# A change to a kernel

A Trainium2 kernel in raw Bass. Each change is traced through the code before it is run; then its result is given, and at the end why.

## The inputs

From the reference program:

~~~python
kernel_name = 'mk_flamingo_gated_d1_seqx_r8_5dbd93'
~~~

The reference program's inputs, by name, type and shape:

~~~text
x: float32 [8, 128, 256]
ctx_2048: float32 [8, 128, 256]
g_xattn: float32 [1]
g_ffn: float32 [1]
L0_xattn_ssm_kernel: float32 [16, 256]
L0_xattn_D: float32 [16]
L0_ffn_w_norm: float32 [256]
L0_ffn_w_router: float32 [256, 32]
L0_ffn_w_gate: float32 [32, 256, 176]
L0_ffn_w_up: float32 [32, 256, 176]
L0_ffn_w_down: float32 [32, 176, 256]
L0_ffn_sw_gate: float32 [256, 704]
L0_ffn_sw_up: float32 [256, 704]
L0_ffn_sw_down: float32 [704, 256]
L0_ffn_w_shared_gate: float32 [256, 1]
~~~

## The kernel

This version passes the check below. Parts that the changes do not touch are left out, as marked.

~~~python
import concourse.bass as bass
from concourse import mybir
from contextlib import ExitStack
F32, F32R, BF16, I32, U32 = mybir.dt.float32, mybir.dt.float32r, mybir.dt.bfloat16, mybir.dt.int32, mybir.dt.uint32
ALU, ACT, AX = mybir.AluOpType, mybir.ActivationFunctionType, mybir.AxisListType
def build(nc, x, ctx, g_xattn, g_ffn, ker, skip, w_norm, w_router, w_gate, w_up, w_down, sw_gate, sw_up,
          sw_down, w_sgate, out, filt_dram, slots_dram, yexp_dram):
    B, P, L = x.shape
    NHEAD = ker.shape[0]
    HD = P // NHEAD
    E, D, F = w_gate.shape
    FS = sw_gate.shape[1]
    TOPK, CAP = 4, 128
    EPS_LN, EPS_RMS = 1e-5, 1e-6
    GB = 2
    G = B // GB
    NB = L // P
    GC = NHEAD * GB * HD
    QH = 4
    UNITS = NB * NHEAD // QH
    HALF = F // 2
    NS = FS // F
    NR = E + 1
    RW, RX = 4, 2
    UN = 2 * RW
    FIRST = 6
    FILL = 2
    ZROWS = E * CAP // P
    SKIP_ROW = 8192.0
    with ExitStack() as es:
        sb = lambda name, shape, dt=F32: es.enter_context(nc.sbuf_tensor(name, shape, dt))
        sem = lambda name: es.enter_context(nc.semaphore(name))
        bank = [es.enter_context(nc.psum_tensor(f"bank{i}", [P, 512], F32)) for i in range(8)]
        ident = sb("ident", [P, P])
        before = sb("before", [P, P], BF16)
# ... lines 36 to 40 left out
        tanh_g = sb("tanh_g", [P, 2])
# ... lines 42 to 68 left out
        arg = sb("arg", [P, B, NR + TOPK])
        onehot = sb("onehot", [P, GB, TOPK, E])
        chosen = sb("chosen", [P, B, E], BF16)
        pick = sb("pick", [P, GB, TOPK, E])
        rowf, dropf = (sb(n, [P, GB, TOPK]) for n in ("rowf", "dropf"))
        pos, posc, kept, wtmp = (sb(n, [P, B, TOPK]) for n in ("pos", "posc", "kept", "wtmp"))
        sumr, rsum, den, rden = (sb(n, [P, B]) for n in ("sumr", "rsum", "den", "rden"))
        row_put = sb("row_put", [P, B * TOPK], I32)
        row_get = sb("row_get", [P, B * TOPK], I32)
        w_tok = sb("w_tok", [P, B, TOPK])
        w_sh = sb("w_sh", [P, B])
# ... lines 80 to 84 left out
        wdn = sb("wdn", [HALF, 2 * RW, 2, D])
        act_g = sb("act_g", [P, 2, F])
        act_u = sb("act_u", [P, 2, F])
        ex = arg
        with ExitStack() as first_use:
            early = lambda name, shape: first_use.enter_context(nc.sbuf_tensor(name, shape, F32))
# ... lines 91 to 101 left out
        ye = toep_flat[:, 2 * RX * D:4 * RX * D].rearrange("p (n d) -> p n d", d=D)
        aT = toep_flat[0:HALF, 4 * RX * D + 4 * P:4 * RX * D + 8 * P].rearrange("p (u c t) -> p u c t", u=2, c=2)
        back = kv[:].rearrange("p g m h n -> p (g m h n)")[:, 0:B * TOPK * D].rearrange("p (t k d) -> p t k d", t=B, k=TOPK)
        def sems(names):
            return [sem(n) for n in names.split()]
        in_filt, in_gates, in_small, in_shared, filt_out, slots_zeroed, rows_put, out_done = sems(
# ... lines 108 to 117 left out
        dve_step, ve_ready, sd_ready, rq_ready, rev_ready, q_ready, t_in, t_out = sems(
            "dve_step ve_ready sd_ready rq_ready rev_ready q_ready t_in t_out")
        kv_ready, kv0_ready, unit_done, unit_read, oT_ready, oT_out = sems("kv_ready kv0_ready unit_done unit_read oT_ready oT_out")
        rv_ask, rv_got, norm_ready, gain_ready, z_ready, base_ready, xnT_out, xnT_ready, logits_done, arg_ready, ex_ready = sems(
            "rv_ask rv_got norm_ready gain_ready z_ready base_ready xnT_out xnT_ready logits_done arg_ready ex_ready")
        chosen_ready, rank_done, route_ready = sems("chosen_ready rank_done route_ready")
        xt_done, x_hi, x_lo, w_hi, w_lo, gu_done, silu_done, a_ready, at_done, at_ready, dn_done, y_ready = sems(
            "xt_done x_hi x_lo w_hi w_lo gu_done silu_done a_ready at_done at_ready dn_done y_ready")
        xs_hi_ready, xs_ready, sgu_done, ssilu_done, sa_ready, sat_done, sat_hi, sat_ready, sdn_done, sy_read = sems(
            "xs_hi_ready xs_ready sgu_done ssilu_done sa_ready sat_done sat_hi sat_ready sdn_done sy_read")
        added, tile_ready = sems("added tile_ready")
        B_OUT = bank[2]
        B_XT = bank[7]
        B_LOG = B_RANK = bank[3]
        UB = [bank[6], bank[0], bank[1], bank[4], bank[5]]
        MORE = UNITS * G // 2
        unit_bank = lambda v: UB[1 + v % 4] if v < MORE else UB[(v - MORE) % 5]
        last_user = lambda v: v - 4 if v < MORE else v - 5
        prep_bank = lambda g, n: bank[2 + 4 * (g % 2) + n]
        def after(eng, semaphore, count, least):
            if not isinstance(count, int) or count >= least:
                eng.wait_ge(semaphore, count)
        block = es.enter_context(nc.Block())
        def w_load(eng, pair, slot):
            two = lambda w: w.rearrange("(n e) r f -> n e r f", e=2)[bass.ds(pair, 1)].rearrange(
                "n e (p c) f -> p (n e) (c f)", c=2)
            eng.dma_start(wgu[:, 2 * slot:2 * slot + 2, 0].rearrange("p e c f -> p e (c f)"), two(w_gate)).then_inc(in_w[slot], 16)
            eng.dma_start(wgu[:, 2 * slot:2 * slot + 2, 1].rearrange("p e c f -> p e (c f)"), two(w_up)).then_inc(in_w[slot], 16)
            eng.dma_start(wdn[:, 2 * slot:2 * slot + 2].rearrange("p e c f -> p e (c f)"), two(w_down)).then_inc(in_w[slot], 16)
# ... lines 147 to 149 left out
        def _(sp):
# ... lines 151 to 181 left out
            def load_rows(pair, slot):
                sp.dma_start(xe[:, 2 * slot:2 * slot + 2], pair_rows(slots_dram, pair)).then_inc(in_xe[slot], 16)
# ... lines 184 to 196 left out
            NP = E // 2
# ... lines 198 to 203 left out
            def store_tile(t):
                sp.dma_start(out[bass.ds(t, 1)].rearrange("o p n -> p (o n)"),
                             x_sb[:, bass.ds(t, 1)].rearrange("p o n -> p (o n)")).then_inc(out_done, 16)
# ... lines 207 to 212 left out
        def products(eng, g, hh, done):
            for m in range(NB):
                half = cT[:, g % 2, m, hh * GC // 2:(hh + 1) * GC // 2].rearrange("p (n i) -> p n i", i=HD)
                n = GC // 2 // HD
                eng.tensor_tensor(
                    kv[:, g % 2, m, hh * NHEAD // 2:(hh + 1) * NHEAD // 2].rearrange("p h (b j i) -> p (h b) j i", b=GB, j=HD),
                    half.unsqueeze(3).broadcast_to((P, n, HD, HD)),
                    half.unsqueeze(2).broadcast_to((P, n, HD, HD)), ALU.mult).then_inc(done, 1)
        @block.gpsimd
        def _(pool):
            nc.gpsimd.memset(ident[:], 0.0).then_inc(pool_step, 1)
            nc.gpsimd.memset(before[:], 0.0).then_inc(pool_step, 1)
            nc.gpsimd.memset(zeros[:], 0.0).then_inc(pool_step, 1)
            nc.gpsimd.memset(ones[:], 1.0).then_inc(consts, 1)
            pool.wait_ge(pool_step, 3)
            nc.gpsimd.affine_select(out=ident[:], in_=ident[:], compare_op=ALU.not_equal, fill=1.0, base=0,
                                    pattern=[[-1, P]], channel_multiplier=1).then_inc(consts, 1)
            nc.gpsimd.affine_select(out=before[:], in_=before[:], compare_op=ALU.is_ge, fill=1.0, base=0,
                                    pattern=[[-1, P]], channel_multiplier=1).then_inc(consts, 1)
            nc.gpsimd.iota(expert_no[:], [[1, E]], base=0, channel_multiplier=0,
                           allow_small_or_imprecise_dtypes=True).then_inc(consts, 1)
            def group_products(g, halves):
                pool.wait_ge(t_out, 4 * g + 2)
                if g >= 2:
                    pool.wait_ge(unit_done, UNITS * (g - 1))
                for hh in halves:
                    products(nc.gpsimd, g, hh, kv_ready)
            def scatter(p):
                pool.wait_ge(route_ready, p + 1)
                for b in range(GB * p, GB * (p + 1)):
                    for k in range(TOPK):
                        c = b * TOPK + k
                        nc.gpsimd.indirect_dma_start(
                            slots_dram, bass.IndirectOffsetOnAxis(ap=row_put[:, c:c + 1], axis=0), z[:, b, :], None,
                            bounds_check=E * CAP - 1, oob_is_err=False).then_inc(rows_put, 16)
            group_products(0, (1,))
            group_products(1, (0, 1))
            group_products(2, (0, 1))
            pool.wait_ge(split_hi, 1)
            nc.gpsimd.tensor_tensor(sgu[1][:].rearrange("p n c f -> p (n c f)"), sgu_raw.rearrange("p n c f -> p (n c f)"),
                                    sgu[0][:].rearrange("p n c f -> p (n c f)").bitcast(F32), ALU.subtract).then_inc(split_lo, 1)
            group_products(3, (0, 1))
            pool.wait_ge(split_hi, 2)
            nc.gpsimd.tensor_tensor(sdn[1][:].rearrange("p s c d -> p (s c d)"), sdn_raw.rearrange("p s c d -> p (s c d)"),
                                    sdn[0][:].rearrange("p s c d -> p (s c d)").bitcast(F32), ALU.subtract).then_inc(split_lo, 1)
            pool.wait_ge(slots_zeroed, 16)
            for p in range(G):
                scatter(p)
            with pool.Fori(0, E // UN) as i:
                for u in range(UN):
                    pool.wait_ge(w_hi, i * UN + (u + 1))
                    nc.gpsimd.tensor_tensor(gu_parts[1][:, u % 2].rearrange("p n c f -> p (n c f)"),
                                            wgu[:, u].rearrange("p n c f -> p (n c f)"),
                                            gu_parts[0][:, u % 2].rearrange("p n c f -> p (n c f)").bitcast(F32), ALU.subtract).then_inc(w_lo, 1)
            for n in range(RX):
                pool.wait_ge(y_out[n], 16 * (E // 2 // RX))
            for t in range(B):
                if t >= 2:
                    pool.wait_ge(in_back[t % 2], 16 * TOPK * (t // 2))
                for k in range(TOPK):
                    c = t * TOPK + k
                    nc.gpsimd.indirect_dma_start(back[:, t, k], None, yexp_dram, bass.IndirectOffsetOnAxis(
                        ap=row_get[:, c:c + 1], axis=0)).then_inc(in_back[t % 2], 16)
        @block.scalar
        def _(act):
            A = nc.scalar.activation
            act.dma_start(skip_sb[:], skip.rearrange("(h o) -> h o", o=1)).then_inc(in_filt, 16)
            def reverse(g):
                act.wait_ge(in_ctx[g], 16)
                if g >= 2:
                    act.wait_ge(t_in, 2 * (g - 2) + 1)
                A(ctx_rev[:, g % 2].rearrange("p b m t -> p (b m) t"),
                  ctx_sb[:, GB * g:GB * (g + 1)].rearrange("p b (m t) -> p (b m) t", m=NB)[:, :, ::-1], ACT.Copy).then_inc(rev_ready, 1)
            def root(n, gs):
                act.wait_ge(ve_ready, n)
                A(sd[:, gs], ve[:, gs], ACT.Sqrt).then_inc(sd_ready, 1)
            def normalise(g):
                act.wait_ge(rq_ready, 2 if g else 1)
                if g >= 2:
                    act.wait_ge(t_in, 2 * (g - 1))
                for j in range(GB):
                    b = GB * g + j
                    A(q_sb[:, g % 2, j], x_sb[:, b], ACT.Identity, bias=nbq[:, b:b + 1], scale=rq[:, b:b + 1]).then_inc(q_ready, 1)
# ... lines 296 to 333 left out
            def roots(p):
                act.wait_ge(rv_ask, 2 * (p + 1))
                A(rv_sd[:], rv_in[:], ACT.Sqrt).then_inc(rv_got, 1)
            def rows(p):
                act.wait_ge(norm_ready, p + 1)
                for j in range(GB):
                    A(z[:, GB * p + j], B_OUT[:, j * L:(j + 1) * L], ACT.Identity, bias=z_bias[:, j:j + 1],
                      scale=rv[:, 1, j:j + 1]).then_inc(z_ready, 1)
            def base(p):
                act.wait_ge(gain_ready, 2 * (p + 1))
                for j in range(GB):
                    A(x_sb[:, GB * p + j], B_OUT[:, j * L:(j + 1) * L], ACT.Identity, bias=b_bias[:, j:j + 1],
                      scale=b_scale[:, j:j + 1]).then_inc(base_ready, 1)
            def rows_T_out(p):
                act.wait_ge(xnT_out, p + 1)
                for c in range(2):
                    A(xnT[:, GB * p:GB * (p + 1), c], B_XT[:].rearrange("p (b c t) -> p b c t", b=GB, c=2)[:, :, c], ACT.Copy,
                      scale=wnc[:, c:c + 1]).then_inc(xnT_ready, 1)
            def exps():
                act.wait_ge(arg_ready, 3)
                A(ex[:], arg[:], ACT.Exp).then_inc(ex_ready, 1)
            def stage(t, u):
                after(act, sgu_done, NS * (t - 1), NS)
                A(xs[0][:, u].rearrange("p c t -> p (c t)"), xnT[:, bass.ds(t, 1)].rearrange("p o c t -> p (o c t)"),
                  ACT.Copy).then_inc(xs_hi_ready, 1)
            def sh_silu(v, u):
                act.wait_ge(sgu_done, v + 1)
                after(act, sa_ready, v - 1, 1)
                A(act_g[:, u], bank[u][:, 0:F], ACT.Silu).then_inc(ssilu_done, 1)
            def sh_aT(v, u):
                act.wait_ge(sat_done, v + 1)
                after(act, sdn_done, v - 1, 1)
                A(aS[0][:, u].rearrange("p c t -> p (c t)"), bank[4 + u][0:HALF, 0:2 * P], ACT.Copy).then_inc(sat_hi, 1)
            def ex_w(e, pair, n):
                slot = n // 2
                if n % 2 == 0:
                    act.wait_ge(in_w[slot], (pair - slot) * (48 // RW) + 48)
                after(act, gu_done, e - 1, 1)
                A(gu_parts[0][:, n % 2].rearrange("p n c f -> p (n c f)"), wgu[:, n].rearrange("p n c f -> p (n c f)"),
                  ACT.Copy).then_inc(w_hi, 1)
# ... lines 374 to 392 left out
            sh_silu(3, 1)
            base(G - 1)
            sh_aT(2, 0)
            for v in range(NS, FILL * NS):
                sh_silu(v, v % 2)
                sh_aT(v - 1, 1 - v % 2)
                if v == NS + 1:
                    stage(FILL, FILL % 2)
                if v in (NS, NS + 2):
                    ex_w((v - NS) // 2, 0, (v - NS) // 2)
            stage(FILL + 1, (FILL + 1) % 2)
            exps()
            sh_aT(FILL * NS - 1, 1)
            def ex_xT(e, u):
                act.wait_ge(xt_done, e + 1)
                after(act, gu_done, e - 1, 1)
                for c in range(2):
                    A(xT_parts[0][:, u, c], bank[2 + u][:, c * P:(c + 1) * P], ACT.Copy, scale=wnc[:, c:c + 1]).then_inc(x_hi, 1)
            def ex_silu(e, u):
                act.wait_ge(gu_done, e + 1)
                if isinstance(e, int) and e < 2:
                    act.wait_ge(sa_ready, FILL * NS)
                else:
                    act.wait_ge(a_ready, e - 1)
                A(act_g[:, u], bank[u][:, 0:F], ACT.Silu).then_inc(silu_done, 1)
            def ex_y(e, pair, n):
                act.wait_ge(dn_done, e + 1)
                slot = n // 2
                after(act, y_out[slot], (pair - slot) * (16 // RX), 1)
                A(ye[:, n], bank[6 + n % 2][:, 0:D], ACT.Copy).then_inc(y_ready, 1)
            def ex_step(t, pair, c, xt=True, gu=True, w=True, y=True):
                if xt:
                    ex_xT(t + 1, (c + 1) % 2)
                if gu:
                    ex_silu(t, c % 2)
                if w:
                    ex_w(t + 2, pair + 1, (c + 2) % UN)
                if y:
                    ex_y(t - 2, pair - 1, (c - 2) % (2 * RX))
# ... lines 432 to 437 left out
            for t in range(E - UN + FIRST, E + 2):
                ex_step(t, t // 2, t % UN, xt=t + 1 < E, gu=t < E, w=False)
                if t == E:
                    act.wait_ge(a_ready, E)
                    sh_silu(FILL * NS, 0)
            for s in range(1, NS):
                v = FILL * NS + s
                sh_silu(v, s % 2)
                sh_aT(v - 1, (s - 1) % 2)
            def sh_tile(t, par, more):
                for s in range(NS):
                    sh_silu(t * NS + s, s % 2)
                    sh_aT(t * NS + (s - 1), (s + 1) % 2)
                    if s == 0 and more:
                        stage(t + 1, 1 - par)
# ... lines 453 to 458 left out
        def _(dve):
            V = nc.vector
            steps = [0]
            def step(ins):
                steps[0] += 1
                ins.then_inc(dve_step, 1)
            def settle():
                dve.wait_ge(dve_step, steps[0])
# ... lines 467 to 470 left out
            def q_stats(g):
                dve.wait_ge(in_x[g], 16)
                for b in range(GB * g, GB * (g + 1)):
                    step(V.bn_stats(stats[:, b], x_sb[:, b]))
            def q_ask(first, last):
                gs = slice(GB * first, GB * (last + 1))
                settle()
                for b in range(gs.start, gs.stop):
                    step(V.bn_aggr(mv[:, b], stats[:, b]))
                settle()
                V.tensor_scalar(ve[:, gs], mv[:, gs, 1], EPS_LN, None, ALU.add).then_inc(ve_ready, 1)
            def q_scales(n, first, last):
                gs = slice(GB * first, GB * (last + 1))
                dve.wait_ge(sd_ready, n)
                step(V.reciprocal(rq[:, gs], sd[:, gs]))
                settle()
                V.scalar_tensor_tensor(out=nbq[:, gs], in0=mv[:, gs, 0], scalar=-1.0, in1=rq[:, gs], op0=ALU.mult,
                                       op1=ALU.mult).then_inc(rq_ready, 1)
# ... lines 489 to 501 left out
            def unit_sum(g, n):
                hq, lb = n // NB, n % NB
                v = UNITS * g + n
                dve.wait_ge(unit_read, v + 1)
                V.tensor_reduce(oT[:, g % 2, lb].rearrange("p (b n) -> p b n", b=GB)[:, :, hq * QH * HD:(hq + 1) * QH * HD],
                                prod[:, v % 3].rearrange("p (b n i) -> p b n i", b=GB, i=HD), AX.X, ALU.add).then_inc(oT_ready, 1)
# ... lines 508 to 548 left out
            def place(p):
                dve.wait_ge(rank_done, p + 1)
                ps = slice(GB * p, GB * (p + 1))
                rank = B_RANK[:, 0:GB * 64].rearrange("p (b n) -> p b n", b=GB)
                step(V.tensor_tensor(pick[:], onehot[:], rank[:, :, 0:E].unsqueeze(2).broadcast_to((P, GB, TOPK, E)), ALU.mult))
                settle()
                step(V.tensor_reduce(pos[:, ps], pick[:], AX.X, ALU.add))
                settle()
                step(V.scalar_tensor_tensor(out=rowf[:], in0=topi[:, ps, 0:TOPK], scalar=float(CAP), in1=pos[:, ps],
                                            op0=ALU.mult, op1=ALU.add))
                step(V.tensor_scalar(dropf[:], pos[:, ps], float(CAP), SKIP_ROW, ALU.is_ge, ALU.mult))
                settle()
                V.tensor_tensor(row_put[:, GB * TOPK * p:GB * TOPK * (p + 1)].rearrange("p (b k) -> p b k", b=GB), rowf[:],
                                dropf[:], ALU.add).then_inc(route_ready, 1)
            def arguments():
                V.tensor_tensor(arg[:, :, 0:E], arg[:, :, 0:E], top[:, :, 0:1].broadcast_to((P, B, E)), ALU.subtract).then_inc(arg_ready, 1)
                V.tensor_scalar(arg[:, :, E:NR], arg[:, :, E:NR], -1.0, None, ALU.mult).then_inc(arg_ready, 1)
                V.tensor_tensor(arg[:, :, NR:], top[:, :, 0:TOPK], top[:, :, 0:1].broadcast_to((P, B, TOPK)),
                                ALU.subtract).then_inc(arg_ready, 1)
            def gather_rows():
                step(V.tensor_scalar(posc[:], pos[:], float(CAP - 1), None, ALU.min))
                step(V.tensor_scalar(kept[:], pos[:], float(CAP), None, ALU.is_lt))
                settle()
                step(V.scalar_tensor_tensor(out=row_get[:].rearrange("p (b k) -> p b k", b=B), in0=topi[:, :, 0:TOPK],
                                            scalar=float(CAP), in1=posc[:], op0=ALU.mult, op1=ALU.add))
            def weights():
                dve.wait_ge(ex_ready, 1)
                step(V.tensor_reduce(sumr[:], ex[:, :, 0:E], AX.X, ALU.add))
                step(V.tensor_scalar(den[:], ex[:, :, E], 1.0, None, ALU.add))
                settle()
                step(V.scalar_tensor_tensor(out=wtmp[:], in0=ex[:, :, NR:], scalar=tanh_g[:, 1:2], in1=kept[:], op0=ALU.mult, op1=ALU.mult))
                step(V.reciprocal(rsum[:], sumr[:]))
                step(V.reciprocal(rden[:], den[:]))
                settle()
                step(V.tensor_scalar(w_sh[:], rden[:], tanh_g[:, 1:2], None, ALU.mult))
                step(V.tensor_tensor(w_tok[:], wtmp[:], rsum[:].unsqueeze(2).broadcast_to((P, B, TOPK)), ALU.mult))
                settle()
            def stage_lo(t, u):
                dve.wait_ge(xs_hi_ready, t + 1)
                V.tensor_tensor(xs[1][:, u].rearrange("p c t -> p (c t)"), xnT[:, bass.ds(t, 1)].rearrange("p o c t -> p (o c t)"),
                                xs[0][:, u].rearrange("p c t -> p (c t)").bitcast(F32), ALU.subtract).then_inc(xs_ready, 1)
            def sh_mul(v, u):
                dve.wait_ge(ssilu_done, v + 1)
                after(dve, sat_done, v - 1, 1)
                V.tensor_tensor(act_u[:, u], act_g[:, u], bank[u][:, F:2 * F], ALU.mult).then_inc(sa_ready, 1)
            def sh_aT(v, u):
                dve.wait_ge(sat_hi, v + 1)
                V.tensor_tensor(aS[1][:, u].rearrange("p c t -> p (c t)"), bank[4 + u][0:HALF, 0:2 * P],
                                aS[0][:, u].rearrange("p c t -> p (c t)").bitcast(F32), ALU.subtract).then_inc(sat_ready, 1)
            def sh_y(t, u):
                dve.wait_ge(sdn_done, t * NS + NS)
                row = x_sb[:, bass.ds(t, 1)].rearrange("p o n -> p (o n)")
                V.scalar_tensor_tensor(out=row, in0=bank[6 + u][:, 0:D], scalar=w_sh[:, bass.ds(t, 1)], in1=row,
                                       op0=ALU.mult, op1=ALU.add).then_inc(sy_read, 1)
            def ex_xT(e, u):
                dve.wait_ge(x_hi, e * 2 + 2)
                for c in range(2):
                    V.scalar_tensor_tensor(out=xT_parts[1][:, u, c], in0=bank[2 + u][:, c * P:(c + 1) * P], scalar=wnc[:, c:c + 1],
                                           in1=xT_parts[0][:, u, c].bitcast(F32), op0=ALU.mult, op1=ALU.subtract).then_inc(x_lo, 1)
# ... lines 608 to 648 left out
            place(G - 1)
            sh_mul(3, 1)
            sh_aT(2, 0)
            for v in range(NS, FILL * NS):
                sh_mul(v, v % 2)
                sh_aT(v - 1, 1 - v % 2)
                if v == NS:
                    arguments()
                if v == NS + 2:
                    gather_rows()
                if v == 2:
                    arguments()
                if v == NS + 1:
                    stage_lo(FILL, FILL % 2)
            stage_lo(FILL + 1, (FILL + 1) % 2)
            sh_aT(FILL * NS - 1, 1)
            ex_xT(0, 0)
            ex_xT(1, 1)
            def ex_mul(e, u):
                dve.wait_ge(silu_done, e + 1)
                after(dve, at_done, e - 1, 1)
                V.tensor_tensor(act_u[:, u], act_g[:, u], bank[u][:, F:2 * F], ALU.mult).then_inc(a_ready, 1)
            def ex_aT(e, u):
                dve.wait_ge(at_done, e + 1)
                after(dve, dn_done, e - 1, 1)
                V.tensor_copy(aT[:, u].rearrange("p c t -> p (c t)"), bank[4 + u][0:HALF, 0:2 * P]).then_inc(at_ready, 1)
            ex_mul(0, 0)
            weights()
            for t in range(1, 4):
                ex_xT(t + 1, (t + 1) % 2)
                ex_mul(t, t % 2)
                ex_aT(t - 1, (t - 1) % 2)
                if t == 1:
                    dve.wait_ge(base_ready, GB * G)
                    for s in range(FILL):
                        sh_y(s, s % 2)
            with dve.Fori(0, (E - 6) // 2) as i:
                for u in range(2):
# ... lines 687 to 691 left out
                ex_mul(t, t % 2)
                ex_aT(t - 1, (t - 1) % 2)
            ex_aT(E - 1, 1)
            def add_row(t, u, k, count=None):
                if k == 0:
                    dve.wait_ge(in_back[u], (t - u) * (16 * TOPK // 2) + 16 * TOPK)
                    if not isinstance(t, int) or t < B - 1:
                        dve.wait_ge(sy_read, t + 1)
                else:
                    dve.wait_ge(added, t * (TOPK - 1) + k if count is None else count)
                row = x_sb[:, bass.ds(t, 1)].rearrange("p o n -> p (o n)")
                last = k == TOPK - 1 and not (isinstance(t, int) and t == B - 1)
                V.scalar_tensor_tensor(out=row, in0=back[:, bass.ds(t, 1), k].rearrange("p o n -> p (o n)"),
                                       scalar=w_tok[:, bass.ds(t, 1), k:k + 1].rearrange("p o k -> p (o k)"),
                                       in1=row, op0=ALU.mult, op1=ALU.add).then_inc(tile_ready if last else added, 1)
            def sh_tile(t, par, more, adds):
                for s in range(NS):
                    sh_mul(t * NS + s, s % 2)
                    sh_aT(t * NS + (s - 1), (s + 1) % 2)
                    if s == 0 and more:
                        stage_lo(t + 1, 1 - par)
                    if s == 1:
                        sh_y(t - 1, 1 - par)
                    adds(s)
            LOOPED = B - FILL - 2
            count_added = [LOOPED * (TOPK - 1)]
            row_done = {}
            def add_late(t, k):
                add_row(t, t % 2, k, row_done.get(t))
                if k < TOPK - 1 or t == B - 1:
                    count_added[0] += 1
                row_done[t] = count_added[0]
            LATE = [[(LOOPED, 0), (LOOPED + 1, 0)]] + [
                [(LOOPED, k), (LOOPED + 1, k), (LOOPED + 2, k - 1)] for k in range(1, TOPK)]
            sh_mul(FILL * NS, 0)
            for s in range(1, NS):
                v = FILL * NS + s
                sh_mul(v, s % 2)
                sh_aT(v - 1, (s - 1) % 2)
            with dve.Fori(0, LOOPED // 2) as i:
                for u in range(2):
                    sh_tile(i * 2 + (FILL + 1 + u), (FILL + 1 + u) % 2, True,
                            lambda s: [add_row(i * 2 + u, u, k) for k in ((), (0,), (1,), (2, 3))[s]])
            sh_tile(B - 1, (B - 1) % 2, False, lambda s: [add_late(t, k) for t, k in LATE[s]])
            for t, k in ((B - 2, 3), (B - 1, 0), (B - 1, 1)):
                add_late(t, k)
            sh_aT(B * NS - 1, 1)
            for t, k in ((B - 1, 2), (B - 1, 3)):
                add_late(t, k)
            dve.wait_ge(added, row_done[B - 1])
            sh_y(B - 1, (B - 1) % 2)
        @block.tensor
        def _(pe):
            T = nc.tensor
            pe.wait_ge(consts, 4)
            def prepare_T(g, n):
                pe.wait_ge(q_ready, GB * (g + 1)) if n else pe.wait_ge(rev_ready, g + 1)
                if g >= 2:
                    pe.wait_ge(t_out, 4 * (g - 2) + 2 * (n + 1))
                for m in range(NB):
                    for j in range(GB):
                        src = q_sb[:, g % 2, j, m * P:(m + 1) * P] if n else ctx_rev[:, g % 2, j, m]
                        last = T.transpose(prep_bank(g, n)[:, (m * GB + j) * P:(m * GB + j + 1) * P], src, ident[:])
                last.then_inc(t_in, 1)
# ... lines 756 to 773 left out
            def out_x(p):
                if p == 0:
                    pe.wait_ge(t_out, 4 * G)
                else:
                    pe.wait_ge(base_ready, GB * p)
                T.matmul(B_OUT[:], ident[:], x_sb[:, GB * p:GB * (p + 1)].rearrange("p b l -> p (b l)"), start=True, stop=False)
# ... lines 780 to 789 left out
            def rows_T(p):
                pe.wait_ge(z_ready, GB * (p + 1))
                for j in range(GB):
                    for c in range(2):
                        last = T.transpose(B_XT[:, (j * 2 + c) * P:(j * 2 + c + 1) * P],
                                           z[:, GB * p + j].rearrange("p (d c) -> p c d", c=2)[:, c], ident[:])
                last.then_inc(xnT_out, 1)
            def logits(p):
                pe.wait_ge(xnT_ready, 2 * (p + 1))
                pe.wait_ge(wr_ready, 1)
                if p:
                    pe.wait_ge(route_ready, p)
                for j in range(GB):
                    for c in range(2):
                        last = T.matmul(B_LOG[:, j * 64:j * 64 + NR], xnT[:, GB * p + j, c], wr[:, c], start=(c == 0), stop=(c == 1))
                last.then_inc(logits_done, 1)
            def ranks(p):
                pe.wait_ge(chosen_ready, p + 1)
                for j in range(GB):
                    b = GB * p + j
                    o = B_RANK[:, j * 64:j * 64 + E]
                    for s in range(b):
                        T.matmul(o, ones[:], chosen[:, s], start=(s == 0), stop=False)
                    last = T.matmul(o, before[:], chosen[:, b], start=(b == 0), stop=True)
                last.then_inc(rank_done, 1)
            PARTS = ((0, 0), (0, 1), (1, 0))
            def sh_gu(v, u, par, s):
                after(pe, sa_ready, v - 1, 1)
                for c in range(2):
                    for n, (a, w) in enumerate(PARTS):
                        last = T.matmul(bank[u][:, 0:2 * F].rearrange("p (n f) -> p n f", n=2), xs[a][:, par, c],
                                        sgu[w][:, :, c, s * F:(s + 1) * F], start=(c == 0 and n == 0), stop=(c == 1 and n == 2))
                last.then_inc(sgu_done, 1)
            def sh_at(v, u):
                pe.wait_ge(sa_ready, v + 1)
                after(pe, sat_ready, v - 1, 1)
                for c in range(2):
                    last = T.transpose(bank[4 + u][0:HALF, c * P:(c + 1) * P],
                                       act_u[:, u].rearrange("p (f c) -> p c f", c=2)[:, c], ident[:])
                last.then_inc(sat_done, 1)
            def sh_dn(t, v, u, par, s):
                pe.wait_ge(sat_ready, v + 1)
                if s == 0:
                    after(pe, sy_read, t - 1, 1)
                for c in range(2):
                    for n, (a, w) in enumerate(PARTS):
                        last = T.matmul(bank[6 + par][:, 0:D], aS[a][:, u, c], sdn[w][:, s, c], start=(s == 0 and c == 0 and n == 0),
                                        stop=(s == NS - 1 and c == 1 and n == 2))
                last.then_inc(sdn_done, 1)
            def sh_unit(t, par, s, first, between=()):
                v = t * NS + s
                if s == 0:
                    pe.wait_ge(xs_ready, t + 1)
                sh_gu(v, s % 2, par, s)
                for step in between:
                    step(G - 1)
                if s >= 1 or not first:
                    sh_at(v - 1, (s - 1) % 2)
                if s >= 2:
                    sh_dn(t, v - 2, s % 2, par, s - 2)
                elif not first:
                    sh_dn(t - 1, v - 2, s % 2, 1 - par, s + 2)
            def sh_end(t, par):
                v = (t + 1) * NS
                sh_dn(t, v - 2, 0, par, NS - 2)
                sh_at(v - 1, 1)
                sh_dn(t, v - 1, 1, par, NS - 1)
            prepare_T(0, 0)
            prepare_T(0, 1)
            prepare_T(1, 0)
# ... lines 860 to 879 left out
            LAST = UNITS * G
# ... lines 881 to 898 left out
            sh_dn(0, 1, 1, 0, 1)
            ranks(G - 1)
            sh_at(2, 0)
            for v in range(NS, FILL * NS):
                sh_unit(v // NS, v // NS % 2, v % NS, False)
            sh_end(FILL - 1, (FILL - 1) % 2)
            def ex_xt(e, pair, n):
                slot = n // 2
                if n % 2 == 0:
                    pe.wait_ge(in_xe[slot], (pair - slot) * (16 // RX) + 16)
                after(pe, x_lo, e * 2 - 2, 1)
                for c in range(2):
                    last = T.transpose(bank[2 + n % 2][:, c * P:(c + 1) * P], xe[:, n].rearrange("p (d c) -> p c d", c=2)[:, c], ident[:])
                last.then_inc(xt_done, 1)
            def ex_gu(e, n):
                u = n % 2
                pe.wait_ge(x_lo, e * 2 + 2)
                pe.wait_ge(w_lo, e + 1)
                if isinstance(e, int) and e < 2:
                    pe.wait_ge(sa_ready, FILL * NS)
                else:
                    pe.wait_ge(a_ready, e - 1)
                for c in range(2):
# ... lines 922 to 925 left out
            def ex_at(e, n):
                u = n % 2
                pe.wait_ge(a_ready, e + 1)
                if isinstance(e, int) and e < 2:
                    pe.wait_ge(sat_ready, FILL * NS)
                else:
                    pe.wait_ge(at_ready, e - 1)
                for c in range(2):
                    last = T.transpose(bank[4 + u][0:HALF, c * P:(c + 1) * P],
                                       act_u[:, u].rearrange("p (f c) -> p c f", c=2)[:, c], ident[:])
                last.then_inc(at_done, 1)
            def ex_dn(e, n):
                u = n % 2
                pe.wait_ge(at_ready, e + 1)
                if isinstance(e, int) and e < 2:
                    pe.wait_ge(sy_read, FILL)
                else:
                    pe.wait_ge(y_ready, e - 1)
                for c in range(2):
                    last = T.matmul(bank[6 + u][:, 0:D], aT[:, u, c], wdn[:, n, c], start=(c == 0), stop=(c == 1))
                last.then_inc(dn_done, 1)
            def ex_step(t, pair, c):
                if not isinstance(t, int) or t + 1 < E:
                    ex_xt(t + 1, pair + (c % 2), (c + 1) % (2 * RX))
                if not isinstance(t, int) or t < E:
                    ex_gu(t, c)
                if not isinstance(t, int) or t >= 2:
                    ex_dn(t - 2, (c - 2) % UN)
                if not isinstance(t, int) or 1 <= t <= E:
                    ex_at(t - 1, (c - 1) % UN)
# ... lines 956 to 961 left out
            for t in range(E - UN + FIRST, E + 1):
                ex_step(t, t // 2, t % UN)
            pe.wait_ge(a_ready, E)
            sh_unit(FILL, FILL % 2, 0, True)
            ex_step(E + 1, (E + 1) // 2, (E + 1) % UN)
            sh_unit(FILL, FILL % 2, 1, True)
            pe.wait_ge(y_ready, E)
            sh_unit(FILL, FILL % 2, 2, True)
            sh_unit(FILL, FILL % 2, 3, True)
            with pe.Fori(0, (B - FILL - 2) // 2) as i:
                for u in range(2):
                    for s in range(NS):
                        sh_unit(i * 2 + (FILL + 1 + u), (FILL + 1 + u) % 2, s, False)
            for s in range(NS):
                sh_unit(B - 1, (B - 1) % 2, s, False)
            sh_end(B - 1, (B - 1) % 2)
_INS = ["x", "ctx_2048", "g_xattn", "g_ffn", "L0_xattn_ssm_kernel", "L0_xattn_D", "L0_ffn_w_norm", "L0_ffn_w_router",
        "L0_ffn_w_gate", "L0_ffn_w_up", "L0_ffn_w_down", "L0_ffn_sw_gate", "L0_ffn_sw_up", "L0_ffn_sw_down",
        "L0_ffn_w_shared_gate"]
def kernel(**inputs):
# ... lines 982 to 988 left out
    for name in _INS:
        a = np.ascontiguousarray(inputs[name])
        arrays[f"in_{name}"] = a
        args.append(nc.dram_tensor(f"in_{name}", a.shape, f32, kind="ExternalInput").ap())
# ... lines 993 to 995 left out
    out = nc.dram_tensor("out", x.shape, f32, kind="ExternalOutput").ap()
    filt = nc.dram_tensor("filt_scratch", (heads, 128 + taps), f32).ap()
    slots = nc.dram_tensor("slots_scratch", (experts * 128, width), f32).ap()
    yexp = nc.dram_tensor("yexp_scratch", (experts * 128, width), f32).ap()
# ... lines 1000 to 1003 left out
~~~

## The check

Each version is built for the chip and then run in the instruction-level simulator with its race detector on. The run must end, and the outputs must be finite and agree with the reference within bounds. A version can fail by a data race, a semaphore race, a deadlock, NaN or inf, wrong values, a read of memory that it has not written, or a refusal by the build. The simulator fills memory that was never written with NaN and refuses most reads of bytes that still belong to an earlier tile.

## Change 1, to the kernel above

~~~diff
--- before.py
+++ after.py
@@ -24,7 +24,8 @@
     RW, RX = 4, 2
     UN = 2 * RW
     FIRST = 6
-    FILL = 2
+    FILL, EXTRA = 2, 2
+    U0 = FILL * NS + EXTRA
     ZROWS = E * CAP // P
     SKIP_ROW = 8192.0
     with ExitStack() as es:
@@ -393,16 +394,17 @@
             sh_silu(3, 1)
             base(G - 1)
             sh_aT(2, 0)
-            for v in range(NS, FILL * NS):
+            for v in range(NS, U0):
+                if v == FILL * NS:
+                    stage(FILL + 1, (FILL + 1) % 2)
                 sh_silu(v, v % 2)
                 sh_aT(v - 1, 1 - v % 2)
                 if v == NS + 1:
                     stage(FILL, FILL % 2)
                 if v in (NS, NS + 2):
                     ex_w((v - NS) // 2, 0, (v - NS) // 2)
-            stage(FILL + 1, (FILL + 1) % 2)
             exps()
-            sh_aT(FILL * NS - 1, 1)
+            sh_aT(U0 - 1, 1)
             def ex_xT(e, u):
                 act.wait_ge(xt_done, e + 1)
                 after(act, gu_done, e - 1, 1)
@@ -411,7 +413,7 @@
             def ex_silu(e, u):
                 act.wait_ge(gu_done, e + 1)
                 if isinstance(e, int) and e < 2:
-                    act.wait_ge(sa_ready, FILL * NS)
+                    act.wait_ge(sa_ready, U0)
                 else:
                     act.wait_ge(a_ready, e - 1)
                 A(act_g[:, u], bank[u][:, 0:F], ACT.Silu).then_inc(silu_done, 1)
@@ -419,7 +421,7 @@
                 act.wait_ge(dn_done, e + 1)
                 slot = n // 2
                 after(act, y_out[slot], (pair - slot) * (16 // RX), 1)
-                A(ye[:, n], bank[6 + n % 2][:, 0:D], ACT.Copy).then_inc(y_ready, 1)
+                A(ye[:, n], bank[7][:, 0:D], ACT.Copy).then_inc(y_ready, 1)
             def ex_step(t, pair, c, xt=True, gu=True, w=True, y=True):
                 if xt:
                     ex_xT(t + 1, (c + 1) % 2)
@@ -439,8 +441,8 @@
                 ex_step(t, t // 2, t % UN, xt=t + 1 < E, gu=t < E, w=False)
                 if t == E:
                     act.wait_ge(a_ready, E)
-                    sh_silu(FILL * NS, 0)
-            for s in range(1, NS):
+                    sh_silu(U0, 0)
+            for s in range(EXTRA + 1, NS):
                 v = FILL * NS + s
                 sh_silu(v, s % 2)
                 sh_aT(v - 1, (s - 1) % 2)
@@ -649,7 +651,9 @@
             place(G - 1)
             sh_mul(3, 1)
             sh_aT(2, 0)
-            for v in range(NS, FILL * NS):
+            for v in range(NS, U0):
+                if v == FILL * NS:
+                    stage_lo(FILL + 1, (FILL + 1) % 2)
                 sh_mul(v, v % 2)
                 sh_aT(v - 1, 1 - v % 2)
                 if v == NS:
@@ -660,8 +664,7 @@
                     arguments()
                 if v == NS + 1:
                     stage_lo(FILL, FILL % 2)
-            stage_lo(FILL + 1, (FILL + 1) % 2)
-            sh_aT(FILL * NS - 1, 1)
+            sh_aT(U0 - 1, 1)
             ex_xT(0, 0)
             ex_xT(1, 1)
             def ex_mul(e, u):
@@ -692,53 +695,46 @@
                 ex_mul(t, t % 2)
                 ex_aT(t - 1, (t - 1) % 2)
             ex_aT(E - 1, 1)
-            def add_row(t, u, k, count=None):
+            def add_row(t, u, k, count):
                 if k == 0:
                     dve.wait_ge(in_back[u], (t - u) * (16 * TOPK // 2) + 16 * TOPK)
                     if not isinstance(t, int) or t < B - 1:
                         dve.wait_ge(sy_read, t + 1)
                 else:
-                    dve.wait_ge(added, t * (TOPK - 1) + k if count is None else count)
+                    dve.wait_ge(added, count)
                 row = x_sb[:, bass.ds(t, 1)].rearrange("p o n -> p (o n)")
                 last = k == TOPK - 1 and not (isinstance(t, int) and t == B - 1)
                 V.scalar_tensor_tensor(out=row, in0=back[:, bass.ds(t, 1), k].rearrange("p o n -> p (o n)"),
                                        scalar=w_tok[:, bass.ds(t, 1), k:k + 1].rearrange("p o k -> p (o k)"),
                                        in1=row, op0=ALU.mult, op1=ALU.add).then_inc(tile_ready if last else added, 1)
-            def sh_tile(t, par, more, adds):
+            def sh_tile(t, par, adds):
                 for s in range(NS):
                     sh_mul(t * NS + s, s % 2)
                     sh_aT(t * NS + (s - 1), (s + 1) % 2)
-                    if s == 0 and more:
+                    if s == 0 and t < B - 1:
                         stage_lo(t + 1, 1 - par)
                     if s == 1:
                         sh_y(t - 1, 1 - par)
-                    adds(s)
-            LOOPED = B - FILL - 2
-            count_added = [LOOPED * (TOPK - 1)]
-            row_done = {}
-            def add_late(t, k):
-                add_row(t, t % 2, k, row_done.get(t))
-                if k < TOPK - 1 or t == B - 1:
-                    count_added[0] += 1
-                row_done[t] = count_added[0]
-            LATE = [[(LOOPED, 0), (LOOPED + 1, 0)]] + [
-                [(LOOPED, k), (LOOPED + 1, k), (LOOPED + 2, k - 1)] for k in range(1, TOPK)]
-            sh_mul(FILL * NS, 0)
-            for s in range(1, NS):
+                    add_next(adds[s])
+            left = [(t, k) for t in range(B) for k in range(TOPK)]
+            count_added = [0]
+            def add_next(n):
+                for _ in range(n):
+                    t, k = left.pop(0)
+                    add_row(t, t % 2, k, count_added[0])
+                    if k < TOPK - 1 or t == B - 1:
+                        count_added[0] += 1
+            sh_mul(U0, 0)
+            for s in range(EXTRA + 1, NS):
                 v = FILL * NS + s
                 sh_mul(v, s % 2)
                 sh_aT(v - 1, (s - 1) % 2)
-            with dve.Fori(0, LOOPED // 2) as i:
-                for u in range(2):
-                    sh_tile(i * 2 + (FILL + 1 + u), (FILL + 1 + u) % 2, True,
-                            lambda s: [add_row(i * 2 + u, u, k) for k in ((), (0,), (1,), (2, 3))[s]])
-            sh_tile(B - 1, (B - 1) % 2, False, lambda s: [add_late(t, k) for t, k in LATE[s]])
-            for t, k in ((B - 2, 3), (B - 1, 0), (B - 1, 1)):
-                add_late(t, k)
+            ADDS = ((0, 0, 0, 0), (0, 0, 0, 2), (1, 1, 2, 2), (1, 1, 2, 2), (1, 1, 2, 2))
+            for t, adds in zip(range(FILL + 1, B), ADDS):
+                sh_tile(t, t % 2, adds)
             sh_aT(B * NS - 1, 1)
-            for t, k in ((B - 1, 2), (B - 1, 3)):
-                add_late(t, k)
-            dve.wait_ge(added, row_done[B - 1])
+            add_next(len(left))
+            dve.wait_ge(added, count_added[0])
             sh_y(B - 1, (B - 1) % 2)
         @block.tensor
         def _(pe):
@@ -836,24 +832,21 @@
                         last = T.matmul(bank[6 + par][:, 0:D], aS[a][:, u, c], sdn[w][:, s, c], start=(s == 0 and c == 0 and n == 0),
                                         stop=(s == NS - 1 and c == 1 and n == 2))
                 last.then_inc(sdn_done, 1)
-            def sh_unit(t, par, s, first, between=()):
+            def sh_unit(t, par, s, under_way=2):
                 v = t * NS + s
                 if s == 0:
                     pe.wait_ge(xs_ready, t + 1)
                 sh_gu(v, s % 2, par, s)
-                for step in between:
-                    step(G - 1)
-                if s >= 1 or not first:
+                if under_way > 0:
                     sh_at(v - 1, (s - 1) % 2)
-                if s >= 2:
+                if under_way > 1 and s >= 2:
                     sh_dn(t, v - 2, s % 2, par, s - 2)
-                elif not first:
+                elif under_way > 1:
                     sh_dn(t - 1, v - 2, s % 2, 1 - par, s + 2)
-            def sh_end(t, par):
-                v = (t + 1) * NS
-                sh_dn(t, v - 2, 0, par, NS - 2)
-                sh_at(v - 1, 1)
-                sh_dn(t, v - 1, 1, par, NS - 1)
+            def sh_end(v, t, par, s):
+                sh_dn(t, v - 1, (s - 1) % 2, par, s - 1)
+                sh_at(v, s % 2)
+                sh_dn(t, v, s % 2, par, s)
             prepare_T(0, 0)
             prepare_T(0, 1)
             prepare_T(1, 0)
@@ -899,9 +892,9 @@
             sh_dn(0, 1, 1, 0, 1)
             ranks(G - 1)
             sh_at(2, 0)
-            for v in range(NS, FILL * NS):
-                sh_unit(v // NS, v // NS % 2, v % NS, False)
-            sh_end(FILL - 1, (FILL - 1) % 2)
+            for v in range(NS, U0):
+                sh_unit(v // NS, v // NS % 2, v % NS)
+            sh_end(U0 - 1, FILL, FILL % 2, EXTRA - 1)
             def ex_xt(e, pair, n):
                 slot = n // 2
                 if n % 2 == 0:
@@ -915,7 +908,7 @@
                 pe.wait_ge(x_lo, e * 2 + 2)
                 pe.wait_ge(w_lo, e + 1)
                 if isinstance(e, int) and e < 2:
-                    pe.wait_ge(sa_ready, FILL * NS)
+                    pe.wait_ge(sa_ready, U0)
                 else:
                     pe.wait_ge(a_ready, e - 1)
                 for c in range(2):
@@ -927,7 +920,7 @@
                 u = n % 2
                 pe.wait_ge(a_ready, e + 1)
                 if isinstance(e, int) and e < 2:
-                    pe.wait_ge(sat_ready, FILL * NS)
+                    pe.wait_ge(sat_ready, U0)
                 else:
                     pe.wait_ge(at_ready, e - 1)
                 for c in range(2):
@@ -937,12 +930,12 @@
             def ex_dn(e, n):
                 u = n % 2
                 pe.wait_ge(at_ready, e + 1)
-                if isinstance(e, int) and e < 2:
+                if isinstance(e, int) and e < 1:
                     pe.wait_ge(sy_read, FILL)
                 else:
-                    pe.wait_ge(y_ready, e - 1)
+                    pe.wait_ge(y_ready, e)
                 for c in range(2):
-                    last = T.matmul(bank[6 + u][:, 0:D], aT[:, u, c], wdn[:, n, c], start=(c == 0), stop=(c == 1))
+                    last = T.matmul(bank[7][:, 0:D], aT[:, u, c], wdn[:, n, c], start=(c == 0), stop=(c == 1))
                 last.then_inc(dn_done, 1)
             def ex_step(t, pair, c):
                 if not isinstance(t, int) or t + 1 < E:
@@ -962,19 +955,18 @@
             for t in range(E - UN + FIRST, E + 1):
                 ex_step(t, t // 2, t % UN)
             pe.wait_ge(a_ready, E)
-            sh_unit(FILL, FILL % 2, 0, True)
+            sh_unit(FILL, FILL % 2, EXTRA, 0)
             ex_step(E + 1, (E + 1) // 2, (E + 1) % UN)
-            sh_unit(FILL, FILL % 2, 1, True)
+            for s in range(EXTRA + 1, NS):
+                sh_unit(FILL, FILL % 2, s, 1)
             pe.wait_ge(y_ready, E)
-            sh_unit(FILL, FILL % 2, 2, True)
-            sh_unit(FILL, FILL % 2, 3, True)
             with pe.Fori(0, (B - FILL - 2) // 2) as i:
                 for u in range(2):
                     for s in range(NS):
-                        sh_unit(i * 2 + (FILL + 1 + u), (FILL + 1 + u) % 2, s, False)
+                        sh_unit(i * 2 + (FILL + 1 + u), (FILL + 1 + u) % 2, s)
             for s in range(NS):
-                sh_unit(B - 1, (B - 1) % 2, s, False)
-            sh_end(B - 1, (B - 1) % 2)
+                sh_unit(B - 1, (B - 1) % 2, s)
+            sh_end(B * NS - 1, B - 1, (B - 1) % 2, NS - 1)
 _INS = ["x", "ctx_2048", "g_xattn", "g_ffn", "L0_xattn_ssm_kernel", "L0_xattn_D", "L0_ffn_w_norm", "L0_ffn_w_router",
         "L0_ffn_w_gate", "L0_ffn_w_up", "L0_ffn_w_down", "L0_ffn_sw_gate", "L0_ffn_sw_up", "L0_ffn_sw_down",
         "L0_ffn_w_shared_gate"]
~~~

### Trace

1. Hunks in the diff's order.
   - Constants: `EXTRA = 2` and `U0 = FILL * NS + EXTRA` are added.
   - ACT: the shared loop runs to U0, `stage(FILL+1)` moves inside it, and the tail is `sh_aT(U0 - 1, 1)`. `ex_silu` waits `sa_ready` U0. `ex_y` reads only bank 7. The resume starts at U0.
   - DVE: the same extension is made. `add_row` takes a count, the final `Fori` becomes a Python loop with `ADDS`, and the late-add lists go.
   - PE: `sh_unit` takes `under_way` and loses `between`. `sh_end(v, t, par, s)` is redefined and called with U0-1.
   - PE experts: `ex_gu` and `ex_at` thresholds become U0. `ex_dn` writes bank 7 and waits `y_ready` e.
   - PE resume: it starts at s = EXTRA.

2. Sizes. Pool runs `group_products` for groups 0 to 3, so G = 4 and B = 8. Five `ADDS` entries over `range(FILL + 1, B)` agree with 3..7. Each entry has four counts and `sh_silu(3, 1)` comes just before the loop from NS, so NS = 4. `NS = FS // F` stands above the new line, so U0 = 10 is defined legally.

3. Staging. Does `stage(3, 1)` at v = 8 overwrite xs slot 1 too early? It waits `sgu_done` 8, meaning units 0..7 (tile 1 included) have finished reading. `stage_lo(3, 1)` waits `xs_hi_ready` 4. PE unit 8 needs `xs_ready` 3, which `stage_lo(2)` supplies at v = 5. The staging order closes.

4. One-off calls in the longer loops: `ex_w` fires at v = 4 and 6, `arguments()` at v = 4 (v == 2 is never reached), and `gather_rows()` at v = 6. Trips 8 and 9 add none of them, so `arg_ready` 3 and the `w_hi` counts stand.

5. PE, trip v = 8: `sh_unit(2, 0, 0)` with `under_way=2` gives `sh_gu(8)` (waits `sa_ready` 7), `sh_at(7)` (waits `sa_ready` 8), and `sh_dn(1, 6, 0, 1, 2)`. Trip v = 9 gives `sh_gu(9)`, `sh_at(8)`, and `sh_dn(1, 7, 1, 1, 3)`, after which `sdn_done` reaches 8. ACT and DVE issue the matching silu, mul and aT work for 8, so these all move.

6. Next on PE is `sh_end(9, 2, 0, 1)`. Its first line is `sh_dn(t, v - 1, (s - 1) % 2, par, s - 1)`, that is `sh_dn(2, 8, 0, 0, 0)`. With s == 0 it executes `after(pe, sy_read, t - 1, 1)`: the count is 1 and the least is 1, so PE waits for `sy_read` >= 1. That wait protects bank 6, where tile 0's result lies until `sh_y(0, 0)` reads it. The old `sh_end` had s of 2 and 3 only, so it never took this wait.

7. Who raises `sy_read` to 1? Only `sh_y` increments it. On DVE the first printed call is in `for t in range(1, 4)` under `if t == 1`, after `ex_xT(0, 0)`, `ex_xT(1, 1)`, `ex_mul(0, 0)`, `weights()`, `ex_xT(2)`, `ex_mul(1)` and `ex_aT(0)`. That place is unchanged.

8. Might a left-out DVE line call `sh_y(0)` earlier? The left-out lines before `place(G - 1)` precede `sh_mul(3, 1)`. `sh_y(0)` waits `sdn_done` 4, which needs the down product of unit 3, which needs `act_u` from `sh_mul(3, 1)`. A call there would block DVE in its own order. It would also use `w_sh`, which `weights()` writes later. So no hidden call can supply the increment.

9. Could DVE still reach its `sh_y` while PE stands in step 6? After trip 9 DVE issues `sh_aT(U0 - 1, 1)`, waiting `sat_hi` 10. ACT's `sh_aT(9, 1)` waits `sat_done` 10. The tenth `sat_done` comes from `sh_at(9, 1)`, the second line of `sh_end`, behind the blocked `sh_dn`. So PE waits for DVE, DVE for ACT, and ACT for PE.

10. Would it open if that pair were passed? `ex_xT(0, 0)` needs `x_hi` from ACT, which needs `xt_done` from PE's `ex_xt(0)`. `ex_xt` is defined after the `sh_end` call, so PE issues it later still. `ex_mul(1)` likewise needs `gu_done`. The cycle has a second, wider arm, and the circular wait holds on every schedule.

11. Bank 6 across the experts, were they reached: the tile 2 sum for s = 0, 1 would rest there with its written bits set. Experts write bank 7 for y, 2 and 3 for xT, and 4 and 5 for aT; `ex_silu` reads banks 0 and 1 (the full `ex_gu` lines are left out). The Trainium skill's PSUM page says a first matmul clears bits only in its own bank and quadrants, so bank 7's `start=True` leaves bank 6 alone. This closes.

12. Bank 7 alone: `ex_dn(e)` waits `y_ready` e, so expert e-1 has been evacuated; expert 0 waits `sy_read` 2. ACT does `ex_y(t-3)` a step before PE needs it. No fault.

13. Resume: PE does `sh_gu(10)`, then `sh_gu(11)` with `sh_at(10)`, then `sh_gu(12)` with `sh_at(11)` and `sh_dn(2, 10, 0, 0, 2)`. DVE and ACT follow the same order. The final `sh_end(31, 7, 1, 3)` has s - 1 = 2 and does not take the `sy_read` branch.

14. Row additions: entries sum to 0, 2, 6, 6, 6 = 20 of 32, with 12 left for the end. Each k > 0 waits for a count that includes the previous addition of its row, and k = 0, in every tile but the last, waits `sy_read` t+1, already issued (tile 4's first addition comes after `sh_y(3)`). These close.

15. The PE lines left out before `sh_dn(0, 1, 1, 0, 1)` might use `sh_unit` with `between`. They are not printed, so nothing rests on them.

16. Weighing: one fault was found, certain whatever the timing. PE's `sh_dn(2, 8, ...)` waits for a read of bank 6 that DVE issues only after expert work which PE has yet to start. No printed earlier access is made unsafe, so the forecast is that the run stops in a deadlock around the first `sh_end`.

Verdict before the run: it deadlocks (chance of passing: 3 in 100).

### Result

The version deadlocked.

~~~text
DeadlockException: Deadlock detected!
simulate(): machine quiescent with 30 timeline(s) still parked — deadlock:
  core 0 I-1506: parked on SemWait { wait: SyncWait { sync_type: semaphore, id: 184, ant_name: Some("sat_hi"), wait_mode: sem_ge_imm, wait_value: Some(10), wait_reg: None }, receive_overhead_ns: 7 }
  core 0 I-2408: parked on SemWait { wait: SyncWait { sync_type: semaphore, id: 187, ant_name: Some("sy_read"), wait_mode: sem_ge_imm, wait_value: Some(1), wait_reg: None }, receive_overhead_ns: 29 }
[cut]
~~~

## Trying a fix

Steps 6 to 9 found it: `sy_read` 1 is PE's wait in `sh_dn(2, 8, 0, 0, 0)`, `sat_hi` 10 is DVE's in `sh_aT(U0 - 1, 1)`; the message is cut. DVE must issue both `sh_y` calls, with `weights()` and the `base_ready` wait, before that `sh_aT`.

~~~diff
--- before.py
+++ after.py
@@ -665,4 +665,8 @@
                 if v == NS + 1:
                     stage_lo(FILL, FILL % 2)
+            weights()
+            dve.wait_ge(base_ready, GB * G)
+            for s in range(FILL):
+                sh_y(s, s % 2)
             sh_aT(U0 - 1, 1)
             ex_xT(0, 0)
@@ -677,13 +681,8 @@
                 V.tensor_copy(aT[:, u].rearrange("p c t -> p (c t)"), bank[4 + u][0:HALF, 0:2 * P]).then_inc(at_ready, 1)
             ex_mul(0, 0)
-            weights()
             for t in range(1, 4):
                 ex_xT(t + 1, (t + 1) % 2)
                 ex_mul(t, t % 2)
                 ex_aT(t - 1, (t - 1) % 2)
-                if t == 1:
-                    dve.wait_ge(base_ready, GB * G)
-                    for s in range(FILL):
-                        sh_y(s, s % 2)
             with dve.Fori(0, (E - 6) // 2) as i:
                 for u in range(2):
~~~

ACT issues `exps()` before its own blocked `sh_aT(9)`, and `arg_ready` 3 and `kept` exist by v = 6, so `weights()` can run. `sdn_done` reaches 8 in PE's trip 9, so both `sh_y` calls finish and `sy_read` releases bank 6. Counts are unchanged. The remaining risk is a second fault in the resumed shared work or in left-out lines; the printed counts there close, so a pass is likely. Chance of passing: 88 in 100.

The patched version passed the check.

The run confirms that the earlier reads cure the deadlock, in the simulator and not on a chip. "DVE must issue both `sh_y` calls" asks too much: PE's wait is for 1, so only `sh_y(0, 0)`, with a wait for tile 0's base and the `w_sh` part of `weights()`, had to precede that `sh_aT`. The patch therefore orders more than the fault requires: `sh_y(1, 1)`, the rest of `weights()` and the wait for the bases of the other tiles could have stayed behind that `sh_aT`. No other printed place needs mending.

## Why change 1 failed

The deciding rule comes from the code: each engine issues its own stream in order, and here the increment stands behind waits that need the parked engine to go on. Before the change `sh_end` passed s = NS-2 and NS-1, so the guard in `sh_dn` for s = 0 was never reached there. The Trainium skill's page on hangs lists unsatisfiable semaphore waits as a cause, so a chip would hang too (not run).

The trace in hindsight. The forecast before the first run was right. Steps 6, 7 and 9 decided it.

Step 14 closes on a reason that is true but does not suffice: "tile 4's first addition comes after `sh_y(3)`". That guarantees only `sy_read` 4, while the addition waits for 5. It is the seventeenth addition, issued at s = 2 of `sh_tile(7)`, after `sh_y(6)`, so the conclusion stands.

Step 8 reasoned about left-out DVE lines, and the message bears it out. Step 15 left the unseen PE lines open; the program built and ran to the parked waits, so they fit the new signature.

The patched version leaves bank 7, the resume and `ADDS`, which steps 11 to 14 describe, as the change wrote them, and it passed.

To carry over. When an in-order stream of pipelined units is extended into the next tile, evaluate every conditional wait at the new tile and stage numbers, and check that the engine that raises the semaphore does not issue that increment behind a wait which, directly or through other engines, needs the waiting engine to go on.
